# A change to a kernel

A Trainium2 kernel in raw Bass. Each change is traced through the code before it is run; then its result is given, and at the end why.

## The inputs

From the reference program:

~~~python
kernel_name = 'mk_xattn_seq_d2_seqx_r4_44d6f7'
~~~

The reference program's inputs, by name, type and shape:

~~~text
x: float32 [2, 512, 320]
ctx_768: float32 [2, 1024, 192]
L0_xattn_Wq: float32 [320, 320]
L0_xattn_Wk: float32 [192, 320]
L0_xattn_Wv: float32 [192, 320]
L0_xattn_Wq_ca: float32 [4, 320]
L0_xattn_Wk_ca: float32 [192, 320]
L0_xattn_Wv_ca: float32 [192, 320]
L0_xattn_Wout: float32 [320, 320]
L0_xattn_b_out: float32 [320]
L1_xattn_n1_g: float32 [320]
L1_xattn_n1_b: float32 [320]
L1_xattn_q1: float32 [320, 320]
L1_xattn_k1: float32 [320, 320]
L1_xattn_v1: float32 [320, 320]
L1_xattn_o1_w: float32 [320, 320]
L1_xattn_o1_b: float32 [320]
L1_xattn_n2_g: float32 [320]
L1_xattn_n2_b: float32 [320]
L1_xattn_q2: float32 [320, 320]
L1_xattn_k2: float32 [192, 320]
L1_xattn_v2: float32 [192, 320]
L1_xattn_o2_w: float32 [320, 320]
L1_xattn_o2_b: float32 [320]
L1_xattn_n3_g: float32 [320]
L1_xattn_n3_b: float32 [320]
L1_xattn_ff_w1: float32 [320, 2560]
L1_xattn_ff_b1: float32 [2560]
L1_xattn_ff_w2: float32 [1280, 320]
L1_xattn_ff_b2: float32 [320]
~~~

## The kernel

This version passes the check below. Parts that the changes do not touch are left out, as marked.

~~~python
import numpy as np
import concourse.bass as bass
from concourse import mybir
F32 = mybir.dt.float32
F32R = mybir.dt.float32r
ALU = mybir.AluOpType
ACT = mybir.ActivationFunctionType
AX = mybir.AxisListType
B, SQ, D = 2, 512, 320
SK, DC = 1024, 192
TOK = B * SQ
TT = TOK // 128
FTILES = [(0, 128), (128, 128), (256, 64)]
KF = len(FTILES)
CT, CP = 2, 96
NCA = 4
UQ = DC
H0, D0 = 8, 40
H1, D1 = 20, 16
FF = 4 * D
FT = FF // 128
EPS = 1e-5
RING = 4
PRING = 4
# ... lines 25 to 28 left out
OBANK = 7
class Attention:
    def __init__(self, name, heads, d, width, stack, nq, qt, keys, lead):
        self.name, self.heads, self.d = name, heads, d
        self.width = width
# ... lines 34 to 39 stand in the diff
        self.keys = keys
        self.row = SK if keys > SQ else SQ
        self.kt = -(-keys // 128)
        self.size = [min(128, keys - 128 * t) for t in range(self.kt)]
        self.chunks = [(c, min(512, keys - c)) for c in range(0, keys, 512)]
        self.items = [(stack * i + e, q, c) for i in range(self.inner) for q in range(self.nqt)
                      for c in range(len(self.chunks)) for e in range(stack)]
        self.per_step = len(self.items) // self.kt
        self.lead = lead
# ... lines 49 to 54 stand in the diff
        return (j % self.stack * self.inner + j // self.stack) * self.nqt + q
A_MAIN = Attention("main", H0, D0, 64, 1, SQ, 128, SK - NCA, 13)
A_CA = Attention("ca", H0, D0, 64, 1, UQ, 96, SQ, 10)
A_SELF = Attention("self", H1, D1, 32, 2, SQ, 128, SQ, 8)
A_CROSS = Attention("cross", H1, D1, 32, 2, SQ, 128, SK, 12)
# ... lines 60 to 63 left out
class Stream:
    def __init__(self, name, attentions, number):
        self.name = name
        self.groups = []
# ... lines 68 to 89 left out
        before = max([self.lead - 1] + reach[:-1])
        return range(before + 1, max(before, reach[-1]) + 1)
    def chunk(self, c):
        if c < len(self.steps):
            i, t = self.steps[c]
            a = self.groups[i].a
            ended = i - 1 if t == 0 and i > 0 else None
            return ended, [(i, m) for m in range(t * a.per_step, (t + 1) * a.per_step)]
        return (len(self.groups) - 1 if c == len(self.steps) else None), []
S_FIRST = Stream("first", (A_MAIN, A_CA), 0)
S_SELF = Stream("self", (A_SELF,), 16)
S_CROSS = Stream("cross", (A_CROSS,), 26)
def build(nc, ins, out_dram):
    at = [16512]
    def place(name, shape, dt=F32, offset=None):
        size = int(np.prod(shape[1:])) * 4
        if offset is None:
            offset = at[0]
            at[0] += -(-size // 32) * 32
        return nc.alloc_sbuf_tensor_at(name, shape, dt, offset=offset)
# ... lines 110 to 117 left out
    onehot = place("onehot", [CP, 2, SQ])
# ... lines 119 to 121 left out
    w_s0 = place("w_s0", [128, KF, D])
# ... lines 123 to 125 left out
    w_s1 = place("w_s1", [128, KF, D])
    w_s2_low = place("w_s2_low", [128, KF, D], F32R, offset=at[0])
# ... lines 128 to 134 stand in the diff
    at_act = at[0]
    act_t = place("act_t", [128, KF, TOK])
    ctx_high = place("ctx_high", [128, B * SK], F32R, offset=at[0])
    resid = place("resid", [128, TT, D])
    r1 = region(20480 + 12288)
# ... lines 140 to 146 left out
    ctx_low = place("ctx_low", [128, B * SK], F32R, offset=r1)
    w_k0_low = place("w_k0_low", [128, CT, D], F32R, offset=r1 + 16384)
# ... lines 149 to 155 stand in the diff
    q_sl = [place(f"q_sl{s}", [128, 1024], F32R, offset=r2 + 12288 * s) for s in range(SLOTS)]
    k_sl = [place(f"k_sl{s}", [128, 2048], F32R, offset=r2 + 12288 * s + 4096) for s in range(SLOTS)]
    probs = place("probs", [128, PRING, 2, SQ], F32, offset=r2 + 49152)
    w_k0_high, w_v0_high, w_k2_high, w_v2_high = (
        place(n, [128, CT, D], F32R, offset=r2 + 12288 * (SLOTS - 1) + 2560 * i)
        for i, n in enumerate(("w_k0_high", "w_v0_high", "w_k2_high", "w_v2_high")))
    w_q1_high, w_k1_high, w_v1_high = (
        place(n, [128, KF, D], F32R, offset=r2 + 12288 * (SLOTS - 1) + 3840 * i)
# ... lines 164 to 180 left out
    ep3 = place("ep3", [32, B, SQ], offset=r2 + 65536)
# ... lines 182 to 185 left out
    turned = place("turned", [128, SQ], offset=r5)
    recip = place("recip", [128, 32])
    ca_nat = place("ca_nat", [NCA, B, DC], offset=r5)
# ... lines 189 to 195 stand in the diff
    std = place("std", [128, TT])
    eps = place("eps", [128, 1])
    ca_raw = place("ca_raw", [128, 2, 8 * KF])
    kbd = place("kbd", [128, B, KF, H0, NCA])
# ... lines 200 to 206 stand in the diff
        return nc.dram_tensor(name, shape, F32, kind="Internal").ap()
    q0_d, x0_d = dram("q0_d", [2, B * D, SQ]), dram("x0_d", [2, B * D, SQ])
# ... lines 209 to 212 left out
    def sem(name):
        count[0] += 1
        return nc.alloc_semaphore(name)
    loads = {
# ... lines 217 to 219 left out
        "d": [(w_kca[:], ins["Wk_ca"]), (w_vca[:], ins["Wv_ca"]), (ctx_last[:], ins["ctx_last"]),
              (w_s1[:], ins["Wout"]), (hmask[:], ins["hmask"])],
        "f": [(act_t[:, :, SQ:TOK], ins["x_t"][:, :, SQ:TOK]), (w_k2[:], ins["k2"]), (w_v2[:], ins["v2"]),
# ... lines 223 to 229 stand in the diff
    loaded_c, loaded_d = sem("loaded_c"), sem("loaded_d")
    loaded_e, loaded_f, loaded_p = sem("loaded_e"), sem("loaded_f"), sem("loaded_p")
    ALL_A, ALL_B, ALL_C, ALL_D, ALL_E, ALL_F, ALL_P = (16 * len(loads[n]) for n in "abcdefp")
    x_stored = sem("x_stored")
    def rows_of(dst, b, m, c, n):
        f0, fn = FTILES[m]
# ... lines 236 to 245 left out
    def terms(w, tiles):
        high, low = w
        full, mixed = tiles
# ... lines 249 to 254 left out
    def feat_job(w, tiles, m, b, c, n, dst):
        f0, fn = FTILES[m]
        return split_job([(wt[:, k, f0:f0 + fn], a) for wt, k, a in terms(w, tiles)], m, b, c, n, dst)
    KP = [128, 64]
# ... lines 259 to 380 left out
    first = Projection("first", first_jobs())
# ... lines 382 to 415 left out
    def pe_projection(pe, ph, jobs=None):
        nb = len(ph.banks)
        for j in ph.jobs if jobs is None else jobs:
# ... lines 419 to 429 left out
            if j["kind"] == "k":
                mm = pe_ca_product(pe, j["mm"][0], ph.vbanks[j["i"] % 2])
            elif j["kind"] == "w":
                mm = pe_ca_output(pe, j["b"], o)
            else:
                for k, (w, a) in enumerate(j["mm"]):
                    mm = nc.tensor.matmul(o, w, a, start=(k == 0), stop=(k == len(j["mm"]) - 1))
# ... lines 437 to 476 left out
    def sp_projection(sp, ph, jobs=None):
# ... lines 478 to 483 left out
    for a, (qd, kd, vc, vw_, dest) in ((A_MAIN, (q0_d, k0_d, v0c, W0, out_t)), (A_CA, (cq_d, x0_d, vxc, W0, ca_t)),
                                       (A_SELF, (q1_d, k1_d, v1c, W1, out_t)),
                                       (A_CROSS, (q2_d, k2_d, v2c, W1, out_t))):
        a.qd, a.kd, a.vc, a.vw, a.dest = qd, kd, vc, vw_, dest
        a.out_done = sem(f"{a.name}_out_done")
    for st in (S_FIRST, S_SELF, S_CROSS):
        n = st.name
        st.score = sem(f"{n}_score")
        st.score_free = sem(f"{n}_score_free")
        st.neg_ready = sem(f"{n}_neg_ready")
        st.m_high = sem(f"{n}_m_high")
        st.pair = sem(f"{n}_pair")
        st.exp = sem(f"{n}_exp")
        st.used = sem(f"{n}_used")
        st.out_read = sem(f"{n}_out_read")
        st.norm = sem(f"{n}_norm")
# ... lines 500 to 504 left out
    for st in (S_FIRST, S_SELF, S_CROSS):
# ... lines 506 to 546 left out
    def sp_load_m(sp, st, i):
# ... lines 548 to 551 left out
        for e in range(a.stack):
            for part in range(2):
                f = a.base(e) + a.rows + part
                sp.dma_start(g.q_t[f:f + 1, 0:cols * a.qt].bitcast(F32).rearrange("o (c n) -> o c n", n=a.qt),
                             msplit[e * cols:(e + 1) * cols, g.turn, part, 0:a.qt].bitcast(F32)).then_inc(
# ... lines 557 to 567 left out
    def sp_first(sp):
        st = S_FIRST
        first.wait_stored(sp)
# ... lines 571 to 579 left out
        sp.wait_ge(second.product, len(second.jobs))
# ... lines 581 to 583 left out
        for i in range(nm):
# ... lines 585 to 587 left out
            if i == 0:
                for dst, part in loads["b"]:
                    sp.dma_start(dst, part).then_inc(loaded_b, 16)
            if i == 1:
                sp.dma_start(resid[:], ins["x"]).then_inc(loaded_x, 16)
            if i == 2:
                sp.wait_ge(x_stored, 16 * 4 * B)
                for dst, part in loads["p"]:
                    sp.dma_start(dst, part).then_inc(loaded_p, 16)
# ... lines 597 to 607 left out
    def sp_self(sp):
        st = S_SELF
        sp_projection(sp, selfp, selfp.jobs[:2 * KF + 2])
        sp.wait_ge(stack_ones, 1)
        selfp.wait_some_stored(sp, 2 * KF)
        sp_load(sp, st, 0)
        sp_projection(sp, selfp, selfp.jobs[2 * KF + 2:])
        for i in range(1, SLOTS - 1):
            sp_load(sp, st, i)
        sp.dma_start(w_s0[:], ins["q2"]).then_inc(loaded_w, 16)
        selfp.wait_stored(sp)
        sp_load_m(sp, st, 0)
        sp.wait_ge(selfv.product, len(selfv.jobs))
        sp.wait_ge(stack_ones, 2)
        sp_load(sp, st, SLOTS - 1)
# ... lines 623 to 627 left out
    def sp_cross(sp):
        st, before = S_CROSS, S_SELF
# ... lines 630 to 633 left out
        crossp.wait_some_stored(sp, KF)
# ... lines 635 to 640 left out
        for i in range(len(st.groups) - 1):
            sp_load_m(sp, st, i + 1)
            if i + SLOTS < len(st.groups):
# ... lines 644 to 650 stand in the diff
            j, q, c = a.items[m]
            k = st.item_use[i, m]
            if m == 0:
                pe.wait_ge(q_loaded[g.place], g.loads)
            pe.wait_ge(st.score_free, k + 1)
# ... lines 656 to 661 left out
        def flip(i):
            g = st.groups[i]
            a = g.a
            k = st.flip_use[i]
            pe.wait_ge(st.neg_ready, i + 1)
# ... lines 667 to 678 stand in the diff
            a = g.a
            sz = a.size[t]
# ... lines 681 to 683 left out
            pe.wait_ge(st.exp, x + 1)
            for half in range(2):
                j = 2 * p + half
                f = a.base(j)
                mm = nc.tensor.matmul(PS[0:sz, 2 * (x % 2) + half, 0:a.nq],
                                      k_view(g)[f:f + a.rows + 2, j // a.stack, t * 128:t * 128 + sz],
                                      q_view(g)[f:f + a.rows + 2, j // a.stack, :], start=True, stop=True)
            mm.then_inc(st.pair, 1)
        def values(i, t, p):
# ... lines 693 to 695 left out
            if t == 0 and p == 0:
                pe.wait_ge(st.out_read, i + 1)
                if a is A_CA and g.n == 0:
                    pe.wait_ge(x_filled, TT)
            x = st.first_pair[i] + t * a.pairs + p
            pe.wait_ge(st.exp, x + 3)
            per = a.groups // B
            tile = g.n // per * (a.row // 128) + t
            for half in range(2):
                j = 2 * p + half
                h = g.n % per * a.g + j
                mm = nc.tensor.matmul(PS[w * j:w * j + w, OBANK, 0:a.nq],
                                      a.vc[0:sz, tile, a.vw * h:a.vw * h + w],
                                      probs[0:sz, x % PRING, half, 0:a.nq],
# ... lines 710 to 718 stand in the diff
            pe.wait_ge(side.padded, side.nv)
        one = st.groups[0].a.pairs == 1
# ... lines 721 to 731 left out
        else:
            for s in range(len(st.steps)):
                for p in range(2):
                    if s + 1 < len(st.steps):
                        scores(*st.steps[s + 1], p)
                    maxima(st.chunks_at(s), p, 2)
# ... lines 738 to 744 stand in the diff
            for p in range(a.pairs):
                act.wait_ge(st.pair, x + 1)
                act.wait_ge(st.used, x + 1)
                nc.scalar.activation(probs[0:a.size[t], x % PRING, :, 0:a.nq],
                                     PS[0:a.size[t], 2 * (x % 2):2 * (x % 2) + 2, 0:a.nq],
# ... lines 750 to 757 stand in the diff
            nch = len(a.chunks)
            dve.wait_ge(st.score_free, 3 + st.item_use[i, len(a.items) - 1] + 1)
            nc.vector.tensor_reduce(negm[0:a.qt, g.turn, 0:a.cols],
                                    maxp[0:a.qt, g.turn, 0:a.cols * nch].rearrange("p (c k) -> p c k", k=nch),
                                    AX.X, ALU.max, negate=True).then_inc(st.neg_ready, 1)
        def reduce(i, m):
# ... lines 764 to 769 left out
            nc.vector.tensor_reduce(maxp[0:a.qt, g.turn, o:o + 1], PS[0:a.qt, SBANKS[k % 3], 0:a.chunks[c][1]],
                                    AX.X, ALU.max).then_inc(st.score_free, 1)
        def halve(i):
            g = st.groups[i]
            a = g.a
            k = st.flip_use[i]
            dve.wait_ge(st.score, k + 1)
            src = PS[0:a.cols, SBANKS[k % 3], 0:a.qt]
            nc.vector.tensor_copy(msplit[0:a.cols, g.turn, 0, 0:a.qt], src).then_inc(st.m_high, 1)
            dve.wait_ge(st.m_high, i + 1)
# ... lines 780 to 786 stand in the diff
                    negate(ended)
                for n, (i, m) in enumerate(items):
                    if n == 1 and normalising is not None:
# ... lines 790 to 796 stand in the diff
        def normalise(i, part):
            g = st.groups[i]
            a = g.a
            n = a.nq // 32
# ... lines 801 to 824 stand in the diff
            normalise(len(st.groups) - 1, part)
# ... lines 826 to 831 left out
    def pool_x_values(pool):
        pool.wait_ge(x_stored, 16 * 4 * B)
        pool_blank(vxc, H0, W0, (0, 32)).then_inc(x_blank, 1)
# ... lines 835 to 840 left out
        pool.wait_ge(x_filled, TT)
# ... lines 842 to 846 left out
    def pool_rows_stacked(pool):
        st = S_FIRST
        pool.wait_ge(st.used, PRING + st.all_pairs)
        pool_blank(v1c, H1, W1, (0,)).then_inc(v1_set, 1)
# ... lines 851 to 856 left out
    def pool_rows_last(pool):
        pool.wait_ge(selfv.product, len(selfv.jobs))
# ... lines 859 to 862 left out
    ca_prod, ca_evac = sem("ca_prod"), sem("ca_evac")
    ca_chain = sem("ca_chain")
    ca_ready = sem("ca_ready")
    def pe_ca_product(pe, w, bank):
        for m, (f0, fn) in enumerate(FTILES):
            for k in range(CT):
                mm = nc.tensor.matmul(PS[0:fn, bank, 8 * m:8 * m + 8], w[0:KP[k], k, f0:f0 + fn],
                                      ctx_last[0:KP[k], k, :], start=(k == 0), stop=(k == CT - 1))
        return mm
    def pe_ca_output(pe, b, out):
        pe.wait_ge(ca_evac, 2)
        for m, (f0, fn) in enumerate(FTILES):
            mm = nc.tensor.matmul(out[0:32, :], vbd[0:fn, b, m, :, :].rearrange("p h t -> p (h t)"),
                                  w_s1[0:fn, m, :], start=(m == 0), stop=(m == KF - 1))
        return mm
    def dve_ca_weights(dve, i):
        for b in range(B):
            for m, (f0, fn) in enumerate(FTILES):
                o = nc.vector.tensor_tensor((kbd, vbd)[i][0:fn, b, m, :, :],
                                            hmask[0:fn, m, :].rearrange("p (h t) -> p h t", t=NCA),
# ... lines 883 to 938 stand in the diff
            self.ftiles = [(0, 128), (128, 128), (256, 128)]
            self.base = norm * TT
            self.end = self.base + TT
        biased = sem("join_biased")
        product = sem("join_product")
        added = sem("join_added")
        chain = sem("join_chain")
        root = sem("join_root")
        normed = sem("join_normed")
# ... lines 948 to 955 stand in the diff
        o.then_inc(jn.biased, 1)
    def early(then):
# ... lines 958 to 974 stand in the diff
            pe.wait_ge(jn.normed, jn.base + t + 1)
            if t >= 2:
                pe.wait_ge(jn.ready, jn.base + t - 1)
            for m, (f0, fn) in enumerate(jn.ftiles):
# ... lines 979 to 984 stand in the diff
            if t >= 2:
                flip(t - 2)
# ... lines 987 to 990 left out
    def dve_join(dve, jn, then=None, splits=None):
        dve.wait_ge(jn.biased, jn.norm + 1)
        for t in range(TT):
            dve.wait_ge(jn.product, jn.base + t + 1)
            nc.vector.tensor_tensor(resid[:, t, :], PS[:, t % 2, 0:D], resid[:, t, :], ALU.add).then_inc(jn.added, 1)
            dve.wait_ge(jn.added, jn.base + t + 1)
            nc.vector.bn_stats(stats[:, :], resid[:, t, :]).then_inc(jn.chain, 1)
            dve.wait_ge(jn.chain, 3 * (jn.base + t) + 1)
            nc.vector.bn_aggr(mv[:, t, :], stats[:, :]).then_inc(jn.chain, 1)
            dve.wait_ge(jn.chain, 3 * (jn.base + t) + 2)
            dve.wait_ge(jn.root, jn.base + t + 1)
            nc.vector.reciprocal(rstd[:, t:t + 1], std[:, t:t + 1]).then_inc(jn.chain, 1)
            dve.wait_ge(jn.chain, 3 * (jn.base + t) + 3)
            if t >= 2:
                dve.wait_ge(jn.flipped, jn.base + t - 1)
            nc.vector.tensor_scalar(xhat[:, t % 2, D:], resid[:, t, 256:D], mv[:, t, 0:1], rstd[:, t:t + 1],
                                    ALU.subtract, ALU.mult)
            nc.vector.tensor_scalar(xhat[:, t % 2, 0:D], resid[:, t, :], mv[:, t, 0:1], rstd[:, t:t + 1],
                                    ALU.subtract, ALU.mult).then_inc(jn.normed, 1)
# ... lines 1010 to 1020 left out
    def act_join(act, jn, then=None, splits=None):
        def flipped(t):
            act.wait_ge(jn.flipped, jn.base + t + 1)
# ... lines 1024 to 1028 left out
            o.then_inc(jn.ready, 1)
        for t in range(TT + 1):
            if t < TT:
                act.wait_ge(jn.chain, 3 * (jn.base + t) + 2)
                nc.scalar.activation(std[:, t:t + 1], mv[:, t, 1:2], ACT.Sqrt, bias=eps[:, :]).then_inc(jn.root, 1)
# ... lines 1034 to 1039 left out
            if t == 4 and then is not None:
                act.wait_ge(jn.ready, jn.base + 4)
# ... lines 1042 to 1051 left out
    split_high, split_low = sem("split_high"), sem("split_low")
    ff_biased, ff_down, ff_out, out_stored = sem("ff_biased"), sem("ff_down"), sem("ff_out"), sem("out_stored")
# ... lines 1054 to 1066 left out
    def after_inner(i):
        parts = []
# ... lines 1069 to 1076 left out
    def is_split(kind, x):
        return FF_SPLITS.index((kind, x)) + 1
    def act_split(act, kind, x):
        raw, high, low = ff_parts(kind, x)
# ... lines 1081 to 1086 left out
        if kind == "act":
            act.wait_ge(join2.ready, join2.base + 4 * (x + 1))
        if kind == "rest":
            high, raw = act_high[:, 2, x * SQ:(x + 1) * SQ], act_t[:, 2, x * SQ:(x + 1) * SQ]
        nc.scalar.copy(high, raw).then_inc(split_high, 1)
    def dve_split(dve, kind, x):
        raw, high, low = ff_parts(kind, x)
        dve.wait_ge(split_high, is_split(kind, x))
        nc.vector.tensor_tensor(low, raw, high.bitcast(F32), ALU.subtract).then_inc(split_low, 1)
# ... lines 1096 to 1098 left out
    def pe_ff(pe):
        def up(i):
            half, m = i // FT, i % FT
            if m == 0:
                pe.wait_ge(split_low, is_split("rest", half))
            if half == 0:
                pe.wait_ge(split_low, is_split("w1", m))
# ... lines 1106 to 1108 left out
            for part in range(2):
                f0 = part * FF + m * 128
                for n, (w, k, a) in enumerate(UP_TERMS):
# ... lines 1112 to 1136 stand in the diff
        for i in range(B * FT):
            act.wait_ge(ff_product, i + 1)
# ... lines 1139 to 1146 left out
    def dve_ff(dve):
        def result(t):
            dve.wait_ge(ff_down, t + 1)
            nc.vector.tensor_tensor(resid[:, t, :], PS[:, 4 + t % 4, 0:D], resid[:, t, :], ALU.add).then_inc(ff_out, 1)
        for part in BEFORE[2:]:
            dve_split(dve, *part)
        for i in range(B * FT):
# ... lines 1154 to 1159 left out
            nc.vector.scalar_tensor_tensor(out=ff_raw[:, m, :], in0=PS[:, 2 * (i % 2), :],
                                           scalar=params[:, 18 + m:19 + m], in1=gelu[:, i % 2, :],
                                           op0=ALU.add, op1=ALU.mult).then_inc(ff_inner, 1)
# ... lines 1163 to 1169 left out
    with block:
        @block.sync
        def _(sp):
            for dst, part in loads["a"]:
                sp.dma_start(dst, part).then_inc(loaded_a, 16)
            for dst, part in loads["c"]:
                sp.dma_start(dst, part).then_inc(loaded_c, 16)
            for dst, part in loads["e"]:
                sp.dma_start(dst, part).then_inc(loaded_e, 16)
            sp_projection(sp, first)
            sp_first(sp)
# ... lines 1181 to 1193 stand in the diff
            for t in range(TT):
                sp.wait_ge(ff_out, t + 1)
                sp.dma_start(out_dram[t * 128:(t + 1) * 128, :], resid[:, t, :]).then_inc(out_stored, 16)
# ... lines 1197 to 1202 stand in the diff
            pe_attention(pe, S_FIRST, side=second)
# ... lines 1204 to 1210 stand in the diff
            pe.wait_ge(loaded_w, 16 * 3)
            pe_join(pe, join1, A_SELF, crossp)
            pe.wait_ge(crossp.low, crossp.ns)
            pe_attention(pe, S_CROSS)
            pe.wait_ge(loaded_w, 16 * 4)
            pe_join(pe, join2, A_CROSS)
# ... lines 1217 to 1222 stand in the diff
            first_in.act(act, "c0", "wk0", "wv0")
            act_projection(act, first, first.jobs[:K0_END])
# ... lines 1225 to 1230 left out
            first.wait_stored(act)
# ... lines 1232 to 1235 left out
            act.wait_ge(loaded_w, 16 * 2)
            self_in.act(act, "wq1", "wk1", "wv1")
            act_ca_tail(act)
            act_join(act, join0, selfp, self_in)
            act.wait_ge(v1_set, 1)
            act_projection(act, selfv)
            act_attention(act, S_SELF)
            act.wait_ge(loaded_w, 16 * 5)
            cross_in.act(act, "wq2")
            act_join(act, join1, crossp, cross_in)
            act_attention(act, S_CROSS)
            act_join(act, join2)
# ... lines 1248 to 1253 stand in the diff
            first_in.dve(dve, "c0", "wk0", "wv0")
            dve_projection(dve, first, first.jobs[:K0_END])
# ... lines 1256 to 1271 left out
        def _(pool):
            nc.gpsimd.memset(eps[:], EPS)
            pool_blank(v0c, H0, W0, (0, 32))
# ... lines 1275 to 1281 stand in the diff
                pool.dma_start(dst, part).then_inc(loaded_f, 16)
            sp_load_m(pool, S_FIRST, 0)
            pool.wait_ge(second.product, len(second.jobs))
# ... lines 1285 to 1291 left out
            pool.wait_ge(join1.biased, 2)
            pool_rows_last(pool)
            pool.wait_ge(join1.normed, join1.end)
            pool_bias(pool, join2)
            pool.wait_ge(join2.normed, join2.end)
# ... lines 1297 to 1299 left out
def kernel(**inputs):
# ... lines 1301 to 1305 left out
    def tiles(a, p=128):
        n = -(-a.shape[0] // p)
        full = _np.zeros((n * p, a.shape[1]), a.dtype)
        full[:a.shape[0]] = a
        return full.reshape(n, p, a.shape[1]).transpose(1, 0, 2)
# ... lines 1311 to 1314 left out
    def by_group(w, heads, d, width):
        g = 128 // width
        full = _np.zeros((heads // g, 128, w.shape[1]), w.dtype)
        for h in range(heads):
            r = width * (h % g)
            full[h // g, r + 1:r + 1 + min(d, 31)] = w[h * d:h * d + min(d, 31)]
            if d > 31:
                full[h // g, r + 33:r + 33 + d - 31] = w[h * d + 31:(h + 1) * d]
# ... lines 1323 to 1328 stand in the diff
    by0, by1 = order(A_MAIN), order(A_SELF)
    x = i["x"].reshape(TOK, D)
    ctx = i["ctx_768"].reshape(B * SK, DC)
    L0, L1 = "L0_xattn_", "L1_xattn_"
# ... lines 1333 to 1341 left out
    feed = {
        "x_t": doubled(tiles(x.T[by0])), "x": tiles(x), "ctx_t": doubled(tiles(ctx.T)),
        "ctx_last": tiles(i["ctx_768"][:, SK - NCA:].reshape(B * NCA, DC).T),
        "ca": i["ctx_768"][:, SK - NCA:].transpose(1, 0, 2),
# ... lines 1346 to 1355 stand in the diff
        "onehot": tiles(one, CP), "hmask": tiles(mask.reshape(D, H0 * NCA)), "ident": _np.eye(128, dtype=f32),
    }
# ... lines 1358 to 1367 left out
~~~

## The check

Each version is built for the chip and then run in the instruction-level simulator with its race detector on. The run must end, and the outputs must be finite and agree with the reference within bounds. A version can fail by a data race, a semaphore race, a deadlock, NaN or inf, wrong values, a read of memory that it has not written, or a refusal by the build. The simulator fills memory that was never written with NaN and refuses most reads of bytes that still belong to an earlier tile.

## Change 1, to the kernel above

~~~diff
--- before.py
+++ after.py
@@ -34,6 +34,7 @@
         self.g = 128 // width
         self.pairs = self.g // 2
         self.groups = B * heads // self.g
+        self.tiles = B * -(-heads // (self.g * stack))
         self.stack, self.inner = stack, self.g // stack
         self.rows = 3 * d
         self.nq, self.qt, self.nqt = nq, qt, nq // qt
@@ -49,6 +50,12 @@
         self.cols = self.g * self.nqt
         self.scale = float(d) ** -0.5
         assert len(self.items) % self.kt == 0
+    def tile(self, n):
+        per = self.groups // B
+        return n // per * (self.tiles // B) + n % per // self.stack
+    def ends_tile(self, n):
+        per = self.groups // B
+        return n % per % self.stack == self.stack - 1 or n % per == per - 1
     def base(self, j):
         return 64 * (j % self.stack)
     def column(self, j, q):
@@ -128,7 +135,10 @@
     w_q_high = place("w_q_high", [128, KF, D], F32R, offset=at[0])
     w_s2 = place("w_s2", [128, KF, D])
     x_high = place("x_high", [128, KF, TOK], F32R, offset=at[0])
-    w_pad_b = place("w_pad_b", [128, 5, D])
+    w_out1 = place("w_out1", [128, 3, D], offset=at[0])
+    w_qt = place("w_qt", [128, KF, 512], offset=at[0])
+    at[0] += 6400
+    w_out2 = place("w_out2", [128, 3, D], offset=at[0])
     w_pad_a = place("w_pad_a", [128, 5, D])
     act_high = place("act_high", [128, KF, TOK], F32R, offset=first_weight)
     act_low = place("act_low", [128, KF, TOK], F32R, offset=at[0])
@@ -149,7 +159,8 @@
     w_v0_low = place("w_v0_low", [128, CT, D], F32R, offset=r1 + 18944)
     w_k2_low = place("w_k2_low", [128, CT, D], F32R, offset=r1 + 21504)
     w_v2_low = place("w_v2_low", [128, CT, D], F32R, offset=r1 + 24064)
-    out_t = place("out_t", [128, 10, SQ], offset=r1)
+    out_t = place("out_t", [128, 8, SQ], offset=r1)
+    packed = place("packed", [128, SQ], offset=r1 + 16384)
     x_high2 = place("x_high2", [128, 2, TOK], F32R, offset=r1 + 20480)
     ca_t = place("ca_t", [128, 8, UQ], offset=r1 + 20480)
     r2 = region(SLOTS * 12288 + PRING * 4096 + 22912 + 22720)
@@ -189,7 +200,6 @@
     r6 = region(3072)
     xhat = place("xhat", [128, 2, 384], offset=r6)
     wqca = place("wqca", [NCA, D], offset=r6)
-    q2t = place("q2t", [128, KF, UQ], offset=r6)
     stats = place("stats", [128, 6])
     mv = place("mv", [128, TT, 2])
     rstd = place("rstd", [128, TT])
@@ -200,7 +210,9 @@
     vbd = place("vbd", [128, B, KF, H0, NCA], offset=r1 + 31744)
     vw = place("vw", [32, B, D], offset=r1 + 30208)
     p3 = place("p3", [CP, B, 2, 32], offset=r1 + 29184)
-    s3 = place("s3", [CP, 2, 32], offset=r1 + 29696)
+    s3 = place("s3", [CP, B, 2, 32], offset=r1 + 29696)
+    ca_share = place("ca_share", [CP, 3, 32], offset=r1 + 26624)
+    kw = place("kw", [128, 4, B, 32], offset=r1 + 27648)
     assert at[0] <= 229344, at[0]
     PS = nc.alloc_psum_tensor("PS", [128, 8, 512], F32)
     def dram(name, shape):
@@ -223,7 +235,7 @@
               (ident[:], ins["ident"]), (wqca[:], ins["Wq_ca"]), (ca_nat[:], ins["ca"])],
         "b": [(onehot[:], ins["onehot"]), (params[:], ins["params"]),
               (brows[:].rearrange("p a d -> p (a d)"), ins["brows"].partition_broadcast(128)), (w_s2[:], ins["v1"])],
-        "p": [(w_pad_b[:], ins["Wq_g"]), (w_pad_a[:], ins["Wout_g"])],
+        "p": [(w_qt[:], ins["Wq_g"]), (w_pad_a[:], ins["Wout_g"])],
     }
     loaded_x, loaded_w = sem("loaded_x"), sem("loaded_w")
     loaded_a, loaded_b = sem("loaded_a"), sem("loaded_b")
@@ -644,7 +656,6 @@
                 sp.wait_ge(st.pair, st.pairs_to(i))
                 sp_load(sp, st, i + SLOTS)
     def pe_attention(pe, st, side=None):
-        pe.sem_inc(st.used, PRING)
         def item(i, m):
             g = st.groups[i]
             a = g.a
@@ -667,12 +678,12 @@
             pe.wait_ge(st.score_free, k + 1)
             nc.tensor.transpose(PS[0:a.cols, SBANKS[k % 3], 0:a.qt], negm[0:a.qt, g.turn, 0:a.cols],
                                 ident[0:a.qt, 0:a.qt]).then_inc(st.score, 1)
-        def maxima(chunks, part=0, of=1):
+        def maxima(chunks, part=0, of=1, flips=True):
             for c in chunks:
                 ended, items = st.chunk(c)
                 for i, m in items[part * len(items) // of:(part + 1) * len(items) // of]:
                     item(i, m)
-                if ended is not None and part == of - 1:
+                if ended is not None and part == of - 1 and flips:
                     flip(ended)
         def scores(i, t, p):
             g = st.groups[i]
@@ -710,9 +721,11 @@
                                       start=(t == 0), stop=(t == a.kt - 1), tile_position=(0, w * j))
             mm.then_inc(st.used, 1)
         for x in range(st.lead):
-            maxima([x])
+            maxima([x], flips=False)
             if side is not None:
                 pe_projection(pe, side, share(side, x, st.lead))
+            if st.chunk(x)[0] is not None:
+                flip(st.chunk(x)[0])
         if side is not None:
             if side.ns:
                 pe.wait_ge(side.low, side.ns)
@@ -738,7 +751,6 @@
                 for p in range(2):
                     values(*st.steps[s], p)
     def act_attention(act, st):
-        act.sem_inc(st.exp, 2)
         x = 0
         for i, t in st.steps:
             a = st.groups[i].a
@@ -750,8 +762,6 @@
                                      ACT.Exp, scale=a.scale).then_inc(st.exp, 1)
                 x += 1
     def dve_attention(dve, st, side=None):
-        dve.sem_inc(st.score_free, 3)
-        dve.sem_inc(st.out_read, 1)
         def negate(i):
             g = st.groups[i]
             a = g.a
@@ -780,7 +790,7 @@
             nc.vector.tensor_tensor(msplit[0:a.cols, g.turn, 1, 0:a.qt], src,
                                     msplit[0:a.cols, g.turn, 0, 0:a.qt].bitcast(F32),
                                     ALU.subtract).then_inc(st.score_free, 1)
-        def maxima(chunks, normalising=None):
+        def maxima(chunks, normalising=None, halves=True):
             for c in chunks:
                 ended, items = st.chunk(c)
                 if ended is not None:
@@ -790,7 +800,7 @@
                         normalise(*normalising)
                         normalising = None
                     reduce(i, m)
-                if ended is not None:
+                if ended is not None and halves:
                     halve(ended)
             if normalising is not None:
                 normalise(*normalising)
@@ -801,24 +811,38 @@
             view = turned[:, 0:a.nq].rearrange("p (b r) -> p b r", r=32)
             if part == 0:
                 dve.wait_ge(st.used, PRING + st.pairs_to(i))
-                if i > 0:
+                if i > 0 and a.stack == 1:
                     before = st.groups[i - 1]
                     dve.wait_ge(before.a.out_done, before.n + 1)
+                if i > 0 and a.stack == 2:
+                    dve.wait_ge(st.norm, 2 * i)
                 nc.vector.transpose(turned[:, 0:a.nq], PS[:, OBANK, 0:a.nq]).then_inc(st.out_read, 1)
             elif part == 1:
                 dve.wait_ge(st.out_read, i + 2)
                 nc.vector.reciprocal(recip[:, 0:n], view[:, :, 0]).then_inc(st.norm, 1)
             elif part == 2:
                 dve.wait_ge(st.norm, 2 * i + 1)
-                nc.vector.tensor_tensor(view, view, recip[:, 0:n].rearrange("p (b o) -> p b o", o=1)
-                                        .to_broadcast([128, n, 32]), ALU.mult).then_inc(st.norm, 1)
-            elif part == 3:
+                share_of = recip[:, 0:n].rearrange("p (b o) -> p b o", o=1)
+                if a.stack == 1:
+                    nc.vector.tensor_tensor(view, view, share_of.to_broadcast([128, n, 32]),
+                                            ALU.mult).then_inc(st.norm, 1)
+                else:
+                    if a.tile(g.n) > 0:
+                        dve.wait_ge(a.out_done, a.tile(g.n))
+                    f = D1 * (g.n % (a.groups // B) % 2)
+                    nc.vector.tensor_tensor(packed[:, :].rearrange("p (b r) -> p b r", r=32)[:, :, f:f + D1],
+                                            view[:, :, 1:1 + D1], share_of.to_broadcast([128, n, D1]),
+                                            ALU.mult).then_inc(st.norm, 1)
+            elif part == 3 and a.ends_tile(g.n):
                 dve.wait_ge(st.norm, 2 * i + 2)
-                nc.vector.transpose(a.dest[:, g.n, 0:a.nq], turned[:, 0:a.nq]).then_inc(a.out_done, 1)
+                nc.vector.transpose(a.dest[:, a.tile(g.n), 0:a.nq], turned[:, 0:a.nq] if a.stack == 1 else packed[:, :]
+                                    ).then_inc(a.out_done, 1)
         for x in range(st.lead):
-            maxima([x])
+            maxima([x], halves=False)
             if side is not None:
                 dve_projection(dve, side, share(side, x, st.lead))
+            if st.chunk(x)[0] is not None:
+                halve(st.chunk(x)[0])
         for s, (i, t) in enumerate(st.steps):
             maxima(st.chunks_at(s), normalising=(i - 1, t) if t < 4 and i > 0 else None)
         for part in range(4):
@@ -883,56 +907,55 @@
                                             ca_raw[0:fn, i, 8 * m + 4 * b:8 * m + 4 * b + 4].rearrange(
                                                 "p (o t) -> p o t", o=1).to_broadcast([fn, H0, NCA]), ALU.mult)
         o.then_inc(ca_evac, 1)
-    def pe_ca_tail(pe):
+    def pe_ca_scores(pe):
+        pe.wait_ge(ca_evac, 1)
+        for g in range(4):
+            for m, (f0, fn) in enumerate(FTILES):
+                mm = nc.tensor.matmul(PS[:, 2, 64 * g:64 * g + 64], w_qt[0:fn, m, 128 * g:128 * g + 128],
+                                      kbd[0:fn, :, m, :, :].rearrange("p b h t -> p b (h t)"),
+                                      start=(m == 0), stop=(m == KF - 1))
+        mm.then_inc(ca_prod, 1)
+        pe.wait_ge(A_CA.out_done, A_CA.groups)
+        pe.wait_ge(ca_ready, 1)
         for b in range(B):
-            pe.wait_ge(A_CA.out_done, A_CA.groups)
-            if b:
-                pe.wait_ge(ca_ready, 5 * b)
-            for m, (f0, fn) in enumerate(FTILES):
+            for h in range(2):
                 for g in range(4):
-                    mm = nc.tensor.matmul(PS[0:fn, m, 0:UQ], w_pad_b[:, g, f0:f0 + fn], ca_t[:, b * 4 + g, :],
+                    mm = nc.tensor.matmul(PS[0:CP, 3, 64 * b + 32 * h:64 * b + 32 * h + 32],
+                                          ca_t[:, b * 4 + g, 96 * h:96 * h + 96], kw[:, g, b, :],
                                           start=(g == 0), stop=(g == 3))
-                mm.then_inc(ca_prod, 1)
-            pe.wait_ge(ca_ready, 5 * b + 3)
+        mm.then_inc(ca_prod, 1)
+    def pe_ca_expand(pe):
+        pe.wait_ge(ca_evac, 4)
+        for b in range(B):
             for h in range(2):
-                for m, (f0, fn) in enumerate(FTILES):
-                    mm = nc.tensor.matmul(PS[0:CP, 3, 32 * h:32 * h + 32], q2t[0:fn, m, 96 * h:96 * h + 96],
-                                          kbd[0:fn, b, m, :, :].rearrange("p h t -> p (h t)"),
-                                          start=(m == 0), stop=(m == KF - 1))
-            mm.then_inc(ca_prod, 1)
-            pe.wait_ge(ca_evac, 2 + 2 * b + 2)
-            for h in range(2):
-                mm = nc.tensor.matmul(PS[0:32, 4, 0:SQ], p3[:, b, h, :], onehot[:, h, :],
+                mm = nc.tensor.matmul(PS[0:32, 6 + b, 0:SQ], p3[:, b, h, :], onehot[:, h, :],
                                       start=(h == 0), stop=(h == 1))
             mm.then_inc(ca_prod, 1)
     def act_ca_tail(act):
+        act.wait_ge(ca_prod, 1)
+        nc.scalar.copy(kw[:, :, :, :].rearrange("p g b c -> p (g b c)"), PS[:, 2, 0:256]).then_inc(ca_ready, 1)
+        act.wait_ge(ca_evac, 3)
+        nc.scalar.activation(p3[:, :, :, :], s3[:, :, :, :], ACT.Exp, scale=A_CA.scale).then_inc(ca_ready, 1)
         for b in range(B):
-            for m, (f0, fn) in enumerate(FTILES):
-                act.wait_ge(ca_prod, 5 * b + m + 1)
-                nc.scalar.copy(q2t[0:fn, m, :], PS[0:fn, m, 0:UQ]).then_inc(ca_ready, 1)
-            act.wait_ge(ca_evac, 2 + 2 * b + 1)
-            nc.scalar.activation(p3[:, b, :, :], s3[:, :, :], ACT.Exp, scale=A_CA.scale).then_inc(ca_ready, 1)
-            act.wait_ge(ca_prod, 5 * b + 5)
-            nc.scalar.copy(ep3[:, b, :], PS[0:32, 4, 0:SQ]).then_inc(ca_ready, 1)
+            act.wait_ge(ca_prod, 3 + b)
+            nc.scalar.copy(ep3[:, b, :], PS[0:32, 6 + b, 0:SQ]).then_inc(ca_ready, 1)
     def dve_ca_tail(dve):
-        for b in range(B):
-            dve.wait_ge(ca_prod, 5 * b + 4)
-            view = "p h (g t) -> p (h g) t"
-            s_in = PS[0:CP, 3, 0:64].rearrange("p (g t) -> p g t", t=NCA)
-            m16 = recip[0:CP, 0:16]
-            nc.vector.tensor_reduce(m16, s_in, AX.X, ALU.max).then_inc(ca_chain, 1)
-            dve.wait_ge(ca_chain, 3 * b + 1)
-            nc.vector.tensor_tensor(s3[:, :, :].rearrange(view, t=NCA), s_in,
-                                    m16.rearrange("p (g o) -> p g o", o=1).to_broadcast([CP, 16, NCA]),
-                                    ALU.subtract).then_inc(ca_evac, 1)
-            dve.wait_ge(ca_ready, 5 * b + 4)
-            e = p3[:, b, :, :].rearrange(view, t=NCA)
-            nc.vector.tensor_reduce(recip[0:CP, 16:32], e, AX.X, ALU.add).then_inc(ca_chain, 1)
-            dve.wait_ge(ca_chain, 3 * b + 2)
-            nc.vector.reciprocal(recip[0:CP, 0:16], recip[0:CP, 16:32]).then_inc(ca_chain, 1)
-            dve.wait_ge(ca_chain, 3 * b + 3)
-            nc.vector.tensor_tensor(e, e, recip[0:CP, 0:16].rearrange("p (g o) -> p g o", o=1)
-                                    .to_broadcast([CP, 16, NCA]), ALU.mult).then_inc(ca_evac, 1)
+        heads = 2 * B * H0
+        def grouped(t):
+            return t[:, :, :, :].rearrange("p b h (g t) -> p (b h g) t", t=NCA)
+        def spread(k):
+            return ca_share[:, k, :].rearrange("p (g o) -> p g o", o=1).to_broadcast([CP, heads, NCA])
+        dve.wait_ge(ca_prod, 2)
+        s_in = PS[0:CP, 3, 0:128].rearrange("p (g t) -> p g t", t=NCA)
+        nc.vector.tensor_reduce(ca_share[:, 0, :], s_in, AX.X, ALU.max).then_inc(ca_chain, 1)
+        dve.wait_ge(ca_chain, 1)
+        nc.vector.tensor_tensor(grouped(s3), s_in, spread(0), ALU.subtract).then_inc(ca_evac, 1)
+        dve.wait_ge(ca_ready, 2)
+        nc.vector.tensor_reduce(ca_share[:, 1, :], grouped(p3), AX.X, ALU.add).then_inc(ca_chain, 1)
+        dve.wait_ge(ca_chain, 2)
+        nc.vector.reciprocal(ca_share[:, 2, :], ca_share[:, 1, :]).then_inc(ca_chain, 1)
+        dve.wait_ge(ca_chain, 3)
+        nc.vector.tensor_tensor(grouped(p3), grouped(p3), spread(2), ALU.mult).then_inc(ca_evac, 1)
     class Join:
         def __init__(self, groups, w, bias, norm, ca):
             self.groups, self.w, self.bias, self.norm, self.ca = groups, w, bias, norm, ca
@@ -948,8 +971,8 @@
         flipped = sem("join_flipped")
         ready = sem("join_ready")
     join0 = Join(4, w_pad_a, 0, 0, True)
-    join1 = Join(5, w_pad_b, 1, 1, False)
-    join2 = Join(5, w_pad_a, 2, 2, False)
+    join1 = Join(3, w_out1, 1, 1, False)
+    join2 = Join(3, w_out2, 2, 2, False)
     def pool_bias(pool, jn):
         for t in range(TT):
             o = nc.gpsimd.tensor_tensor(resid[:, t, :], resid[:, t, :], brows[:, jn.bias, :], ALU.add)
@@ -958,17 +981,21 @@
         n = len(then.jobs) // 2
         return {TT - 3 + i: then.jobs[i * n // 3:(i + 1) * n // 3] for i in range(3)}, then.jobs[n:]
     def pe_join(pe, jn, a, then=None):
-        pe.wait_ge(a.out_done, a.groups)
-        if jn.ca:
-            pe.wait_ge(ca_ready, 10)
-        def product(t):
+        pe.wait_ge(a.out_done, a.tiles)
+        def outputs(t):
             b, c = t // 4, (t % 4) * 128
             if t >= 2:
                 pe.wait_ge(jn.added, jn.base + t - 1)
             for g in range(jn.groups):
                 mm = nc.tensor.matmul(PS[:, t % 2, 0:D], out_t[:, b * jn.groups + g, c:c + 128], jn.w[:, g, :],
                                       start=(g == 0), stop=(g == jn.groups - 1 and not jn.ca))
+            return mm
+        def product(t):
+            b, c = t // 4, (t % 4) * 128
+            mm = None if jn.ca and t < 2 else outputs(t)
             if jn.ca:
+                if t % 4 == 0:
+                    pe.wait_ge(ca_ready, 3 + b)
                 mm = nc.tensor.matmul(PS[:, t % 2, 0:D], ep3[:, b, c:c + 128], vw[:, b, :], start=False, stop=True)
             mm.then_inc(jn.product, 1)
         def flip(t):
@@ -979,6 +1006,11 @@
                 mm = nc.tensor.transpose(PS[0:fn, 4 + t % 2, 128 * m:128 * m + 128], xhat[:, t % 2, f0:f0 + fn],
                                          ident[:, :])
             mm.then_inc(jn.flipped, 1)
+        if jn.ca:
+            pe_ca_scores(pe)
+            outputs(0)
+            outputs(1)
+            pe_ca_expand(pe)
         for t in range(TT + 2):
             if t < TT:
                 product(t)
@@ -1112,25 +1144,29 @@
                     mm = nc.tensor.matmul(PS[:, 2 * (i % 2) + part, :], w[:, k, f0:f0 + 128], a[:, k, cols],
                                           start=(n == 0), stop=(n == len(UP_TERMS) - 1))
             mm.then_inc(ff_product, 1)
-        def down(t):
-            if t % 4 == 0:
-                pe.wait_ge(split_low, is_split("inner", FT * (t // 4 + 1) - 1))
-            if t >= 4:
+        def down(t, parts):
+            if t >= 4 and parts[0] == 0:
                 pe.wait_ge(ff_out, t - 3)
             rows = slice((t % 4) * 128, (t % 4 + 1) * 128)
-            for m in range(FT):
+            for m in parts:
+                if t % 4 == 0:
+                    pe.wait_ge(split_low, is_split("inner", FT * (t // 4) + m))
                 for n, (a, w) in enumerate(((ff_high, w2_high), (ff_high, w2_low), (ff_low, w2_high))):
                     mm = nc.tensor.matmul(PS[:, 4 + t % 4, 0:D], a[:, m, rows], w[:, m, :],
                                           start=(m == 0 and n == 0), stop=(m == FT - 1 and n == 2))
-            mm.then_inc(ff_down, 1)
+            if parts[-1] == FT - 1:
+                mm.then_inc(ff_down, 1)
         for i in range(FT + 2):
             up(i)
         for t in range(4):
-            down(t)
+            down(t, range(FT))
         for i in range(FT + 2, 2 * FT):
             up(i)
-        for t in range(4, TT):
-            down(t)
+        for t in range(4, TT - 1):
+            down(t, range(FT - 1))
+        for t in range(4, TT - 1):
+            down(t, range(FT - 1, FT))
+        down(TT - 1, range(FT))
     def act_ff(act):
         for part in BEFORE[2:]:
             act_split(act, *part)
@@ -1181,13 +1217,13 @@
             sp.wait_ge(second.product, len(second.jobs))
             for dst, name in ((w_s0, "q1"), (w_s1, "k1")):
                 sp.dma_start(dst[:], ins[name]).then_inc(loaded_w, 16)
-            sp.wait_ge(ca_prod, 10)
-            sp.dma_start(w_pad_b[:], ins["o1_g"]).then_inc(loaded_w, 16)
+            sp.wait_ge(ca_prod, 1)
+            sp.dma_start(w_out1[:], ins["o1_g"]).then_inc(loaded_w, 16)
             sp.wait_ge(join0.product, join0.end)
-            sp.dma_start(w_pad_a[:], ins["o2_g"]).then_inc(loaded_w, 16)
+            sp.dma_start(w_out2[:], ins["o2_g"]).then_inc(loaded_w, 16)
             sp_self(sp)
             sp_cross(sp)
-            sp.wait_ge(A_CROSS.out_done, A_CROSS.groups)
+            sp.wait_ge(A_CROSS.out_done, A_CROSS.tiles)
             sp.dma_start(w1_raw[:], ins["ff_w1"]).then_inc(w1_loaded, 16)
             sp.wait_ge(join2.product, join2.end)
             sp.dma_start(w2_raw[:], ins["ff_w2"]).then_inc(w2_loaded, 16)
@@ -1197,6 +1233,8 @@
             sp.wait_ge(out_stored, 16 * TT)
         @block.tensor
         def _(pe):
+            for st in (S_FIRST, S_SELF, S_CROSS):
+                pe.sem_inc(st.used, PRING)
             pe_projection(pe, first)
             pe.wait_ge(first.low, first.ns)
             pe.wait_ge(first.padded, first.nv)
@@ -1204,7 +1242,6 @@
             pe.wait_ge(S_FIRST.out_read, 1 + len(S_FIRST.groups))
             pe.wait_ge(loaded_b, ALL_B)
             pe.wait_ge(loaded_p, ALL_P)
-            pe_ca_tail(pe)
             pe_join(pe, join0, A_MAIN, selfp)
             pe.wait_ge(selfp.low, selfp.ns)
             pe_attention(pe, S_SELF, side=selfv)
@@ -1217,6 +1254,8 @@
             pe_ff(pe)
         @block.scalar
         def _(act):
+            for st in (S_FIRST, S_SELF, S_CROSS):
+                act.sem_inc(st.exp, 2)
             act.wait_ge(loaded_a, ALL_A)
             first_in.act(act, "x0", "wq")
             act.wait_ge(loaded_c, ALL_C)
@@ -1248,6 +1287,9 @@
             act_ff(act)
         @block.vector
         def _(dve):
+            for st in (S_FIRST, S_SELF, S_CROSS):
+                dve.sem_inc(st.score_free, 3)
+                dve.sem_inc(st.out_read, 1)
             dve.wait_ge(loaded_a, ALL_A)
             first_in.dve(dve, "x0", "wq")
             dve.wait_ge(loaded_c, ALL_C)
@@ -1275,7 +1317,7 @@
             pool_blank(v2c, H1, W1, (0,)).then_inc(pads_set, 1)
             pool.wait_ge(pads_set, 1)
             pool_rows_first(pool, range(SLOTS - 1), 1)
-            pool.wait_ge(loaded_c, ALL_C)
+            pool.wait_ge(first.low, first.ns)
             for dst, part in loads["d"]:
                 pool.dma_start(dst, part).then_inc(loaded_d, 16)
             for dst, part in loads["f"]:
@@ -1323,6 +1365,12 @@
         if heads // g < 5:
             full = _np.concatenate([full, _np.zeros((5 - heads // g, 128, w.shape[1]), w.dtype)])
         return full.transpose(1, 0, 2)
+    def by_pair(w):
+        full = _np.zeros((128, 3, w.shape[1]), w.dtype)
+        for h in range(H1):
+            r = 32 * (h % 4) + D1 * (h // 4 % 2)
+            full[r:r + D1, h // 8] = w[h * D1:(h + 1) * D1]
+        return full
     def order(a):
         return _np.array([(n * a.g + a.stack * j + e) * a.d + f for n in range(a.heads // a.g)
                           for e in range(a.stack) for f in range(a.d) for j in range(a.inner)])
@@ -1346,10 +1394,10 @@
         "Wq": doubled(tiles(i[L0 + "Wq"][by0][:, by0])), "Wout": tiles(i[L0 + "Wout"]),
         "Wk": doubled(tiles(i[L0 + "Wk"][:, by0])), "Wv": doubled(tiles(i[L0 + "Wv"])),
         "Wk_ca": tiles(i[L0 + "Wk_ca"]), "Wv_ca": tiles(i[L0 + "Wv_ca"]), "Wq_ca": i[L0 + "Wq_ca"][:, by0],
-        "Wq_g": by_group(i[L0 + "Wq"], H0, D0, 64), "Wout_g": by_group(i[L0 + "Wout"], H0, D0, 64),
+        "Wq_g": tiles(by_group(i[L0 + "Wq"], H0, D0, 64)[:, 0:4].transpose(2, 1, 0).reshape(D, 512)), "Wout_g": by_group(i[L0 + "Wout"], H0, D0, 64),
         "q1": doubled(tiles(i[L1 + "q1"][:, by1])), "k1": doubled(tiles(i[L1 + "k1"][:, by1])), "v1": doubled(tiles(i[L1 + "v1"])),
         "q2": doubled(tiles(i[L1 + "q2"][:, by1])), "k2": doubled(tiles(i[L1 + "k2"][:, by1])), "v2": doubled(tiles(i[L1 + "v2"])),
-        "o1_g": by_group(i[L1 + "o1_w"], H1, D1, 32), "o2_g": by_group(i[L1 + "o2_w"], H1, D1, 32),
+        "o1_g": by_pair(i[L1 + "o1_w"]), "o2_g": by_pair(i[L1 + "o2_w"]),
         "ff_w1": doubled(tiles(i[L1 + "ff_w1"])), "ff_w2": tiles(i[L1 + "ff_w2"]),
         "params": _np.concatenate(cols, axis=1),
         "brows": _np.concatenate([i[L0 + "b_out"], i[L1 + "o1_b"], i[L1 + "o2_b"], i[L1 + "ff_b2"]]),
~~~

### Trace

1. The hunks in order.
- `Attention` gains `tiles`, `tile`, `ends_tile`.
- `w_pad_b` becomes `w_out1` and `w_qt` at one offset, and `w_out2` shares `w_pad_a`'s offset.
- `out_t` shrinks to 8 tiles; `packed` is new at r1+16384. `q2t` goes, `s3` doubles, `ca_share` and `kw` are new in r1.
- The initial `sem_inc`s on `used`, `exp`, `score_free` and `out_read` move to the block heads.
- `flip` and `halve` move behind the side projection in the lead.
- `normalise` packs two groups per tile for stack 2.
- The CA tail is rewritten over banks 2, 3, 6, 7, with new counts on `ca_prod`, `ca_ready`, `ca_evac`.
- `join1` and `join2` use 3 tiles; join0 runs `outputs(0)` and `outputs(1)` early.
- `down` is split into parts.
- SP's waits, the Pool wait before loads "d" and the host layouts change.

2. Placement. `w_pad_b` took 5*320*4 = 6400 bytes. `w_qt` takes 3*512*4 = 6144 and `w_out1` 3840, and `at[0] += 6400` keeps every later address. In r1: `out_t` 0..16384, `packed` ..18432, `ca_t` 20480..26624, `ca_share` 26624..27008, `kw` 27648..28672, `p3` 29184..29696, `s3` 29696..30208, `vw` from 30208. None of these new ranges collide. `x_high2` spans 20480..28672 and covers `kw` and `ca_share`. A later ACT write to it in join0 follows ACT's wait `ca_prod` >= 4, which PE gives only after `pe.wait_ge(ca_evac, 4)`; both buffers are dead by then.

3. Packing. A_SELF has g=4, 10 groups and 2*ceil(20/8) = 6 tiles. For n=0..4, `tile` is 0,0,1,1,2 and `ends_tile` is F,T,F,T,T; n=5 gives tile 3 and n=9 gives tile 5. That makes six increments, matching `a.tiles` in `pe_join` and in SP's wait. Could `packed` be transposed with unwritten columns? Tile 0 follows n=0 (f=0) and n=1 (f=16), so all 32 columns of each block exist. At n=4 columns 16..31 hold group 3's finite values, and `by_pair` has zeros there: h=16..19 fill only rows 32*(h%4)+0..15.

4. Ordering of `packed` and `turned`. Group i>0 waits `st.norm >= 2*i`, so the previous product has read `turned`. The first write of a new tile waits `out_done >= tile`: n=2 waits 1, n=5 waits 3, n=9 waits 5, all already given. The transpose waits `norm >= 2*i+2`. Head h lands on partition 32*(h%4)+16*(h//4%2) of tile h//8, which is the row of `by_pair`. For stack 1, n%1==0 makes `ends_tile` always true.

5. CA algebra. `w_qt[f, 128g+r]` is Wq_g[r,g,f]: the host transpose (2,1,0) gives [320,4,128], then 512 columns. `kw` = sum over f of w_qt*kbd, and the score = sum over r,g of ca_t*kw, the same product reassociated. Bank 2 columns 64g+32b+c match `p (g b c)`. The moving operand is [fn,2,32] against a [128,64] output: 64 elements each, both fp32. How the builder compares those two shapes is not printed, so a small doubt stays.

6. CA counts.
- `ca_prod`: 1 for kw, 2 for scores, 3 and 4 for expand.
- `ca_ready`: 1 kw copy, 2 exp, 3 and 4 ep3.
- `ca_evac`: 2 before, 3 subtract, 4 multiply.

PE waits ready 1 before scores; DVE waits prod 2; ACT waits evac 3; DVE waits ready 2; PE waits evac 4; ACT waits prod 3 and 4. No cycle. `grouped` gives 32 groups of 4, and `s_in` covers 128 columns.

7. PSUM. `outputs(0)` opens bank 0 and leaves it open while bank 1 and banks 6, 7 are written. The Trainium skill's PSUM page says a starting matmul clears bits only in its own bank and quadrants, so bank 0's partial survives to the `start=False, stop=True` product. Scores sit in bank 3 and kw in bank 2, each group closed before the next starts. Bank 7 was last read by the S_FIRST transposes, and `pe.wait_ge(S_FIRST.out_read, 1 + len(...))` closes that. `product(0)` waits `ca_ready` 3 and `product(4)` waits 4.

8. SP's early load. `w_out1` overwrites `w_qt` after `ca_prod` 1, placed on the last matmul that reads `w_qt`; matmuls complete in order. Could its `loaded_w` increments meet ACT's `wait_ge(loaded_w, 16 * 2)`? Formerly `ca_prod` 10 put ACT past that wait; now nothing printed does. Yet the earlier version already has `pe.wait_ge(loaded_w, 16 * 3)` with loads 4 and 5 of the same SP queue issued before it, and it passed this checker. That is evidence about the detector's treatment of one queue, not a hardware guarantee; some risk remains.

9. Moved credits. ACT's two `exp` credits used to come after its projection evacuation. Can PE now overwrite banks 0..3 while ACT reads? Before S_SELF stands `pe.wait_ge(selfp.low, selfp.ns)`, before S_CROSS `crossp.low`, and sides end in `side.low` and `side.padded`. Join products in banks 0, 1 are consumed before `jn.normed`, which `flip` awaits. ACT's own writes to `probs` also need `st.pair`. Whether the "k" and "w" jobs of `second` are covered by `padded` is in lines left out.

10. Lead reorder. PE at x: items, side jobs, flip. DVE at x: negate, reduces, side jobs, halve. Both move alike, so `score` numbering holds and neither side's projection awaits the flip.

11. `down`. FT=10. t=0 waits for inner 0..9 one at a time. t=4 parts 0..8 wait for inner 10..18, t=5 and t=6 inherit these, then t=4 m=9 waits for inner 19. Banks 4, 5, 6 hold open groups and bank 7 is separate. `ff_down` rises once per t, in order 0..7. w2's splits may sit between inner splits; their placement in `after_inner` is left out. `up(11)` reuses banks 2 and 3, but the wait that would put DVE well ahead is also left out.

12. Pool now waits `first.low` before loads "d" and "f". This would hang only if `first` needed "d" or "f". The printed inputs of `first` are x0, wq, c0, wk0, wv0 from a and c; the rest of its jobs is not printed.

13. Weighing. No printed line leads to a certain failure. The riskiest new access is the first S_SELF and S_CROSS pair writes under early `exp` credits, closed by the `low` and `padded` waits. Next come the w2 read order, the `loaded_w` wait and the Pool wait. The forecast is a pass.

Verdict before the run: it passes the check (chance of passing: 70 in 100).

### Result

The version failed with a semaphore race.

~~~text
SemaphoreRace: SP (I-373) increments semaphore 101:loaded_w from 32 to 48 and is not ordered after Activation (I-6294)'s wait for it >= 32, which can be met by SP (I-370) (incremented it to 16), SP (I-371) (incremented it to 32) and also by SP (I-371) (incremented it to 32) and this update: on hardware the wait may pass after either.
~~~

## Trying a fix

Step 8 of the trace found this. Load 3 (`w_out1`, I-373) takes `loaded_w` from 32 to 48 after only `ca_prod` 1, unordered after ACT's wait for 32. One of loads I-370 and I-371, plus I-373, could meet it. `sp.wait_ge(loaded_w, 32)` supplies order; load 4 gets the like.

~~~diff
--- before.py
+++ after.py
@@ -1219,6 +1219,8 @@
                 sp.dma_start(dst[:], ins[name]).then_inc(loaded_w, 16)
             sp.wait_ge(ca_prod, 1)
+            sp.wait_ge(loaded_w, 16 * 2)
             sp.dma_start(w_out1[:], ins["o1_g"]).then_inc(loaded_w, 16)
             sp.wait_ge(join0.product, join0.end)
+            sp.wait_ge(loaded_w, 16 * 3)
             sp.dma_start(w_out2[:], ins["o2_g"]).then_inc(loaded_w, 16)
             sp_self(sp)
~~~

Load 3 is issued only after the two increments that ACT counts, so it cannot stand in for either. Load 4 likewise follows load 3, which PE's wait for 48 needs. Both new SP waits count only loads already issued, so they add no cycle, and no total changes. The remaining risk is a second fault hidden behind this one, in the moved credits, the CA rewrite or the split `down`. A pass is more likely than not. Chance of passing: 77 in 100.

The patched version passed the check.

The run confirms that the reported race is gone; the patched version was not run on a chip. The patch cures the fault: neither `q1` nor `k1` can still be in flight when `o1_g` is issued. It gives up the overlap of those loads with the third. The second hunk orders `o2_g` behind `o1_g` for PE's wait for 48. No run tested it alone, and the kernel before the change passed without it.

## Why change 1 failed

An increment that a wait did not count is safe when it is ordered after the wait, or after the increments that the wait counted. The Trainium skill's DMA page gives the reason: completion is not FIFO per issuing engine, and in-flight DMAs sharing a semaphore can fill each other's count. Before the change, `ca_prod` 10 needed ACT's work in `act_ca_tail`, which follows its wait. The patch supplies the second order instead.

The trace in hindsight. Step 8 reached the exact pair and the lost protection: "Formerly `ca_prod` 10 put ACT past that wait; now nothing printed does." It then excused the race because `pe.wait_ge(loaded_w, 16 * 3)` had passed with later loads issued on the same queue. That acceptance was of a different wait and increments, was never shown to cover this pair, and the message does not explain it. The patched version orders load 4 after the first three loads as well.

The decisive count was available: 16 from `k1` plus 16 from `o1_g` equals the 32 awaited, and `ca_prod` 1 needs nothing that ACT does after its wait. Step 13 then ranked this among minor doubts. The check judges which increments can meet a wait, so the timing of one run is no defence. The byte totals of step 2 and the counts of step 6 hold when recounted.

To carry over. When a change weakens the wait in front of a DMA that increments a shared semaphore, check that every earlier, smaller wait on that semaphore, or else every increment it counts, is still ordered before the new issue point. If neither is, and other increments can sum to its value, it can be a race even on one issuing queue.
